# A change to a kernel

A Trainium2 kernel in raw Bass. Each change is traced through the code before it is run; then its result is given, and at the end why.

## The inputs

From the reference program:

~~~python
kernel_name = 'mk_vit_tower_d1_tok_img256_r4_719273'
~~~

The reference program's inputs, by name, type and shape:

~~~text
x: float32 [64, 1, 84, 84]
L0_tok_W: float32 [7, 64]
L0_tok_b: float32 [64]
L0_attn_Q: float32 [8, 32, 64]
L0_attn_K: float32 [8, 32, 64]
L0_attn_VO: float32 [8, 64, 64]
L0_ffn_gamma: float32 [64]
L0_ffn_beta: float32 [64]
L0_ffn_Wr: float32 [64, 8]
L0_ffn_br: float32 [8]
L0_ffn_W1: float32 [8, 64, 128]
L0_ffn_b1: float32 [8, 128]
L0_ffn_W2: float32 [8, 128, 64]
L0_ffn_b2: float32 [8, 64]
~~~

## The kernel

This version passes the check below. Parts that the changes do not touch are left out, as marked.

~~~python
import concourse.bass as bass
from concourse import mybir
from contextlib import ExitStack
F32 = mybir.dt.float32
F32R = mybir.dt.float32r
BF16 = mybir.dt.bfloat16
ALU = mybir.AluOpType
ACT = mybir.ActivationFunctionType
AX = mybir.AxisListType
IMGS, PX, T, D = 64, 84, 64, 64
GRID = 8
HEADS, R = 8, 32
EXPERTS, HID = 8, 128
HALVES, PAIRS = 2, 16
NPAIR = HALVES * PAIRS
GP = 4
GCOL = GP * 2 * T
NG = NPAIR // GP
TOK = IMGS * T
MAPS = 7
FROWS = 64
QCOL = 512
NQ = TOK // (2 * QCOL)
EPS = 1e-5
BIG = -3.0e38
MAGIC = 0x5F3759DF
I32 = mybir.dt.int32
BUSY = (3, 10, 9, 9)
X_BANKS = (0, 1, 2, 3, 5, 6, 7, 5)
def vit_block(nc, x, tok_w, tok_b, wq, wk, wvo, gamma, beta, wr, br, w1, b1, w2, b2,
              ops_c, square_c, pick_c, out):
    ctx = ExitStack()
    with ctx:
        def sb(name, shape, dt=F32):
            return ctx.enter_context(nc.sbuf_tensor(name, shape, dt))
        def sem(name):
            return ctx.enter_context(nc.semaphore(name))
# ... lines 38 to 70 left out
        xT = sb("xT", [128, TOK], F32R)
        xfT = sb("xfT", [128, TOK], F32R)
        mean = sb("mean", [128, 8 * NQ])
        var = sb("var", [128, 8 * NQ])
# ... lines 75 to 90 left out
        rs = sb("rs", [128, 2, HEADS])
        oT = sb("oT", [128, NPAIR * T])
        w1_s = sb("w1_s", [128, EXPERTS * HID])
        w1a = sb("w1a", [128, EXPERTS * HID], F32R)
        w1b = sb("w1b", [128, EXPERTS * HID], F32R)
        b1_s = sb("b1_s", [HID, EXPERTS])
        b1f = sb("b1f", [HID, EXPERTS])
        w2_s = sb("w2_s", [HID, EXPERTS, D])
        b2_s = sb("b2_s", [24, D])
        b2r = sb("b2r", [24, D])
        b2p = sb("b2p", [24, 3, D], BF16)
        wr_s = sb("wr_s", [128, EXPERTS])
        wrab = sb("wrab", [128, 2 * EXPERTS], F32R)
        br_s = sb("br_s", [128, EXPERTS])
        brf = sb("brf", [128, EXPERTS])
        lg = sb("lg", [128, 16, EXPERTS])
        lg2 = sb("lg2", [128, 16, EXPERTS])
        oh1 = sb("oh1", [128, 16, EXPERTS])
        oh2 = sb("oh2", [128, 16, EXPERTS])
        ca = sb("ca", [128, 16, EXPERTS])
        top1 = sb("top1", [128, 16])
        top2 = sb("top2", [128, 16])
        at = sb("at", [128, 16])
        lead = sb("lead", [128, 2, 16])
        g1 = sb("g1", [128, 16])
        g2 = sb("g2", [128, 16])
        gp = sb("gp", [128, 16, 3, EXPERTS], BF16)
        gT = sb("gT", [24, TOK], BF16)
        gTs = sb("gTs", [24, 2 * QCOL], BF16)
        banks = ctx.enter_context(nc.psum_tensor("banks", [128, 8, 512], F32))
        ps = [banks[:, b, :] for b in range(8)]
        VPB, TB, OB, SIDE = ps[4], ps[5], ps[6], ps[7]
        YB = ps[6]
        ld_x = [sem(f"ld_x{c}") for c in range(4)]
        ld_row, ld_con, ld_tok, ld_att, ld_ffn, ld_ffp = (sem(n) for n in ("ld_row", "ld_con", "ld_tok", "ld_att", "ld_ffn", "ld_ffp"))
        busy_sb = sem("busy_sb")
        zeroed, consts, wtok_sb, wprep, bias_mm, bias_sb = (sem(n) for n in ("zeroed", "consts", "wtok_sb", "wprep", "bias_mm", "bias_sb"))
        t0_mm, t0_act, t0_dve, t1_mm, t1_act, t1_dve = (sem(n) for n in ("t0_mm", "t0_act", "t0_dve", "t1_mm", "t1_act", "t1_dve"))
        ft_mm, ft_sb, mean_mm, h_mm, h_sb = (sem(n) for n in ("ft_mm", "ft_sb", "mean_mm", "h_mm", "h_sb"))
        qk_mm, qk_half, qk_sb = sem("qk_mm"), sem("qk_half"), sem("qk_sb")
        dve_step = sem("dve_step")
        centred, squared, normed, part1, part2 = (sem(n) for n in ("centred", "squared", "normed", "part1", "part2"))
        xt_mm, xt_act, xt_dve = sem("xt_mm"), sem("xt_act"), sem("xt_dve")
        x_mm, x_sb, prep_mm, prep_sb = sem("x_mm"), sem("x_sb"), sem("prep_mm"), sem("prep_sb")
        s_mm, mx_done, s_sub, e_done, sm_done, r_done, p_norm = (sem(n) for n in (
            "s_mm", "mx_done", "s_sub", "e_done", "sm_done", "r_done", "p_norm"))
        t_mm, t_sb, v_mm, v_sb, o_mm, o_sb = (sem(n) for n in ("t_mm", "t_sb", "v_mm", "v_sb", "o_mm", "o_sb"))
        side_mm, side_free = sem("side_mm"), sem("side_free")
        join_mm, join_sb, mean_sb, lg_sb, pool_step = (sem(n) for n in ("join_mm", "join_sb", "mean_sb", "lg_sb", "pool_step"))
        rstd_sb, gates_mm, gates_sb = sem("rstd_sb"), sem("gates_mm"), sem("gates_sb")
        lead_v, lead_t, gate_sp = sem("lead_v"), sem("lead_t"), sem("gate_sp")
        gts_sb, u_mm, g_mm, hid_sb, hw_sb, y_mm, y_sb, yt_mm, h_out, stored = (sem(n) for n in (
            "gts_sb", "u_mm", "g_mm", "hid_sb", "hw_sb", "y_mm", "y_sb", "yt_mm", "h_out", "stored"))
        block = ctx.enter_context(nc.Block())
        def halfs(t, f):
            return t[:, 2 * f:2 * f + 2].rearrange("p k a j e -> p (k a j) e")
        def centre(engine, f):
            c = slice(16 * f, 16 * f + 16)
            return engine.tensor_tensor(halfs(xc, f), halfs(h, f), mean[:, c].unsqueeze(2).to_broadcast([128, 16, D]), ALU.subtract)
        def apply(engine, f):
            c = slice(16 * f, 16 * f + 16)
            return engine.tensor_tensor(halfs(sq, f), halfs(xc, f), rstd[:, c].unsqueeze(2).to_broadcast([128, 16, D]), ALU.mult)
        def second_part(engine, f):
            c = slice(16 * f, 16 * f + 16)
            return engine.tensor_tensor(x12[:, c, 1, :], halfs(sq, f), x12[:, c, 0, :], ALU.subtract)
        def gates(engine, link, f):
            up = lambda ap: ap.unsqueeze(2).to_broadcast([128, 16, EXPERTS])
            engine.wait_ge(lead_t, f + 1)
            engine.tensor_scalar(g1[:, :], lead[:, 1, :], 0.5, 0.5, ALU.mult, ALU.add)
            link(engine.tensor_scalar(g2[:, :], lead[:, 1, :], -0.5, 0.5, ALU.mult, ALU.add))
            engine.tensor_tensor(oh1[:, :, :], oh1[:, :, :], up(g1[:, :]), ALU.mult)
            link(engine.tensor_tensor(oh2[:, :, :], oh2[:, :, :], up(g2[:, :]), ALU.mult))
            link(engine.tensor_tensor(oh1[:, :, :], oh1[:, :, :], oh2[:, :, :], ALU.add))
        def gate_parts(engine, link):
            link(engine.tensor_copy(gp[:, :, 0, :], oh1[:, :, :]))
            link(engine.tensor_tensor(oh2[:, :, :], oh1[:, :, :], gp[:, :, 0, :], ALU.subtract))
            link(engine.tensor_copy(gp[:, :, 1, :], oh2[:, :, :]))
            engine.tensor_tensor(gp[:, :, 2, :], oh2[:, :, :], gp[:, :, 1, :], ALU.subtract).then_inc(gate_sp, 1)
        def attention(slot, side):
            with slot.engine.Fori(0, NG // 4) as i:
                for q in range(2):
                    for p in range(GP):
                        slot(i * 2 + q, q, p, i * (2 * GP) + (q * GP + p), 2)
            for g in range(NG // 2, NG):
                for p in range(GP):
                    slot(g, g % 2, p, g * GP + p, min(2, NG - 1 - g))
                    side(0, (g - NG // 2) * GP + p)
        def feed_forward(step, side, before_loop=lambda: None):
            for k in range(NQ // 2):
                step(k, lambda n: side(1, 8 * k + n))
            before_loop()
            with step.engine.Fori(NQ // 2, NQ) as k:
                step(k, lambda n: None)
        def on(engine):
            def mark(f):
                f.engine = engine
                return f
            return mark
# ... lines 189 to 206 left out
        def _(pool):
# ... lines 208 to 222 left out
            steps = [0]
            def link(ins):
                steps[0] += 1
                ins.then_inc(pool_step, 1)
                pool.wait_ge(pool_step, steps[0])
            pool.wait_ge(ld_ffn, 16 * 4)
            pool.tensor_copy(pick[:, :, :], pick_f[:, :, :]).then_inc(wprep, 1)
            pool.wait_ge(ld_ffp, 16 * 11)
            link(pool.tensor_copy(b2p[:, 0, :], b2_s[:, :]))
            link(pool.tensor_tensor(b2r[:, :], b2_s[:, :], b2p[:, 0, :], ALU.subtract))
            link(pool.tensor_copy(b2p[:, 1, :], b2r[:, :]))
            pool.tensor_tensor(b2p[:, 2, :], b2r[:, :], b2p[:, 1, :], ALU.subtract).then_inc(wprep, 1)
            pool.wait_ge(mean_sb, 1)
            pool.wait_ge(h_sb, 2)
            centre(pool, 1).then_inc(centred, 1)
            def norm(n, b):
                pool.wait_ge(r_done, n + 1)
                pool.tensor_tensor(
                    pn[:, b, :].rearrange("p (q o u) -> p o q u", o=2, u=T),
                    ex[:, b, :].rearrange("p (o q u) -> p o q u", o=2, u=T),
                    rs[:, b, :].rearrange("p (o q) -> p o q", o=2).unsqueeze(3).to_broadcast([128, 2, 4, T]),
                    ALU.mult).then_inc(p_norm, 1)
            norm(0, 0)
            @on(pool)
            def slot(g, gb, p, n, left):
                if p < GP - 1 or left >= 1:
                    norm(n + 1, (p + 1) % 2)
# ... lines 250 to 259 left out
        def _(act):
# ... lines 261 to 267 left out
            for c in (1, 3):
                act.wait_ge(t0_mm, c + 1)
                act.activation(t0[:, 4 * c:4 * c + 4, :].rearrange("p m w -> p (m w)"), ps[c][:, 0:4 * PX], ACT.Copy).then_inc(t0_act, 1)
            for c in (1, 3):
                act.wait_ge(t1_mm, c + 1)
                act.activation(t1[:, :, 4 * c:4 * c + 4, :].rearrange("w r m i -> w m r i"),
                               ps[4 + c][0:PX, :].rearrange("w (m r i) -> w m r i", m=4, i=GRID), ACT.Copy).then_inc(t1_act, 1)
            def residual(f):
                for a in range(2):
                    act.wait_ge(h_mm, 2 * f + a + 1)
                    if f == 0:
                        act.wait_ge(centred, a + 1)
                    act.activation(h[:, 2 * f:2 * f + 2, a, :, :], ps[2 + 2 * f + a][:, :].rearrange("p (q j e) -> p q j e", q=2, e=D),
                                   ACT.Copy).then_inc(h_sb, 1)
            def squares(f, count):
                act.wait_ge(centred, count)
                act.activation(halfs(sq, f), halfs(xc, f), ACT.Square).then_inc(squared, 1)
            def first_part(f, count):
                act.wait_ge(normed, count)
                act.activation(x12[:, 16 * f:16 * f + 16, 0, :].bitcast(F32R), halfs(sq, f), ACT.Copy).then_inc(part1, 1)
            def xt_out(c):
                act.wait_ge(xt_mm, c + 1)
                f, q, a = c // 4, (c // 2) % 2, c % 2
                act.activation(
                    xT[:, :].rearrange("p (f m a j i) -> p f a j m i", f=2, m=PAIRS, a=2, i=GRID)[:, f, a, 4 * q:4 * q + 4],
                    ps[X_BANKS[c]][:, :].rearrange("p (j m i) -> p j m i", j=4, i=GRID), ACT.Copy).then_inc(xt_act, 1)
            squares(0, 2)
            residual(1)
            residual(0)
            act.wait_ge(qk_mm, 1)
            act.activation(qk1[:, :], ps[6][:, :], ACT.Copy, scale=1.0 / 8.0).then_inc(qk_half, 1)
            squares(1, 3)
            first_part(0, 1)
            xt_out(1)
            xt_out(3)
            def x_twice(g, gb):
                act.wait_ge(x_mm, g + 1)
                act.activation(xd[:, gb, :], SIDE[:, :], ACT.Copy).then_inc(x_sb, 1)
            def prep(k, gb, q, bank=VPB):
                act.wait_ge(prep_mm, k + 1)
                act.activation(gq[:, gb, q, :], bank[:, :], ACT.Copy).then_inc(prep_sb, 1)
            def exps(n, b):
                act.wait_ge(s_sub, n + 1)
                act.activation(ex[:, b, :], sc[:, b, :], ACT.Exp).then_inc(e_done, 1)
            def values(n, b):
                act.wait_ge(v_mm, n + 1)
                act.activation(vv[:, b].rearrange("p a q e -> p (a q e)"), VPB[:, :], ACT.Copy).then_inc(v_sb, 1)
            x_twice(0, 0)
            for k in range(6):
# ... lines 317 to 325 left out
            def slot(g, gb, p, n, left):
                act.wait_ge(t_mm, n + 1)
                act.activation(pT[:, p % 2, :], TB[:, :], ACT.Copy).then_inc(t_sb, 1)
                if p == 0 and left >= 1:
                    x_twice(g + 1, 1 - gb)
                if p < GP - 1 or left >= 1:
                    values(n + 1, (p + 1) % 2)
                if isinstance(n, int):
                    between(0, n - NPAIR // 2)
                if p < 2 and left >= 1:
                    prep(n + 6, 1 - gb, p + 2)
                if p >= 2 and left >= 2:
                    prep(n + 6, gb, p - 2)
                if p < 2 or left >= 1:
                    exps(n + 2, p % 2)
                if p == GP - 1:
                    act.wait_ge(o_mm, g + 1)
                    act.activation(
                        oT[:, :].rearrange("p (j c) -> p j c", j=GRID)[:, :, bass.ds(g * (GP * GRID), GP * GRID)].rearrange("p j (m i) -> p j m i", i=GRID),
                        OB[:, 0:GP * T].rearrange("p (m j i) -> p j m i", m=GP, j=GRID), ACT.Copy).then_inc(o_sb, 1)
            def input_out(f, c):
                act.wait_ge(side_mm, 6 * f + 1 + c)
                act.activation(xfT[:, f * 2048 + c * 512:f * 2048 + c * 512 + 512], SIDE[:, :], ACT.Copy).then_inc(side_free, 1)
            def lead_out(f):
                act.wait_ge(lead_v, f + 1)
                act.activation(lead[:, 1, :], lead[:, 0, :], ACT.Tanh, scale=0.5).then_inc(lead_t, 1)
            def gates_out(f):
                act.wait_ge(side_mm, 6 * f + 6)
                act.activation(gT[:, f * 2048:f * 2048 + 1024], SIDE[0:24, :].bitcast(BF16), ACT.Copy).then_inc(side_free, 1)
            def side(f, step):
                if step == (2, 1)[f]:
                    squares(f, 4 + f)
                if f == 1 and step == 5:
                    first_part(1, 4)
                first = (6, 7)[f]
                if first <= step < first + 4:
                    input_out(f, step - first)
                if f == 1 and step == 13:
                    lead_out(1)
                if f == 0 and step == 14:
                    gates_out(0)
                if f == 0 and step == 15:
                    units(0, 0)
                if f == 1 and step == 15:
                    gates_out(1)
            def between(f, step):
                if step == 5:
                    first_part(0, 3)
                if step == 13:
                    lead_out(0)
            def units(k, n):
                for a in range(2):
                    b = 2 * (n % 2) + a
                    act.wait_ge(u_mm, k * 16 + (2 * n + a + 1))
                    act.activation(hid[:, b, :], ps[b][:, :], ACT.Gelu, bias=b1f[:, n:n + 1]).then_inc(hid_sb, 1)
            attention(slot, side)
            @on(act)
            def step(k, side):
                for n in range(EXPERTS):
                    if n or not (isinstance(k, int) and k == 0):
                        units(k, n)
                    side(n)
                act.wait_ge(y_mm, k * 8 + 8)
                act.activation(yT[:, :], YB[:, :], ACT.Copy).then_inc(y_sb, 1)
            feed_forward(step, side)
        @block.vector
        def _(dve):
            steps = [0]
            def link(ins):
                steps[0] += 1
                ins.then_inc(dve_step, 1)
                dve.wait_ge(dve_step, steps[0])
            def rsqrt(y, v, half_v, t, first, last):
                if first == 0:
                    dve.tensor_scalar(half_v, v, -0.5, None, ALU.mult)
                    link(dve.tensor_scalar(y.bitcast(I32), v.bitcast(I32), 1, None, ALU.logical_shift_right))
                    link(dve.tensor_scalar(y.bitcast(I32), y.bitcast(I32), -1.0, float(MAGIC), ALU.mult, ALU.add))
                for _ in range(first, last):
                    link(dve.tensor_tensor(t, y, y, ALU.mult))
                    link(dve.tensor_tensor(t, t, half_v, ALU.mult))
                    link(dve.scalar_tensor_tensor(y, t, 1.5, y, op0=ALU.add, op1=ALU.mult))
            def weights(part):
                if part == 0:
                    dve.wait_ge(ld_ffn, 16 * 4)
                    dve.wait_ge(ld_ffp, 16 * 11)
                    link(dve.tensor_scalar(w1a[:, :], w1_s[:, :], gam[:, :], None, ALU.mult))
                    dve.scalar_tensor_tensor(w1b[:, :], w1_s[:, :], gam[:, :], w1a[:, :].bitcast(F32),
                                             op0=ALU.mult, op1=ALU.subtract).then_inc(wprep, 1)
                if part == 1:
                    link(dve.tensor_scalar(wrab[:, 0:EXPERTS], wr_s[:, :], gam[:, :], None, ALU.mult))
                    dve.scalar_tensor_tensor(wrab[:, EXPERTS:2 * EXPERTS], wr_s[:, :], gam[:, :], wrab[:, 0:EXPERTS].bitcast(F32),
                                             op0=ALU.mult, op1=ALU.subtract).then_inc(wprep, 1)
                if part == 2:
                    dve.wait_ge(bias_mm, 1)
                    dve.tensor_tensor(b1f[:, :], b1_s[:, :], ps[7][:, 128:136], ALU.add).then_inc(bias_sb, 1)
                    dve.tensor_tensor(brf[:, :], br_s[:, :], ps[7][:, 136:144], ALU.add).then_inc(bias_sb, 1)
            dve.memset(busy[:, :], 1.0).then_inc(busy_sb, 1)
            dve.wait_ge(ld_con, 16)
            dve.tensor_copy(identb[:, :], ident[:, :]).then_inc(consts, 1)
            dve.tensor_copy(fold[:, :], fold_f[:, :]).then_inc(consts, 1)
            dve.wait_ge(ld_tok, 64)
            link(dve.reduce_sum(wavg[:, :], wrep[:, :], axis=AX.X))
            link(dve.tensor_scalar(wavg[:, :], wavg[:, :], 1.0 / D, None, ALU.mult))
            dve.tensor_scalar(wmean[:, :], mask[:, :], wavg[:, :], None, ALU.mult).then_inc(wtok_sb, 1)
            dve.tensor_tensor(wtok[:, :, :], wrep[:, :].unsqueeze(1).to_broadcast([128, GRID, D]),
                              mask[:, :].unsqueeze(2).to_broadcast([128, GRID, D]), ALU.mult).then_inc(wtok_sb, 1)
            for c in (0, 2):
                dve.wait_ge(t0_mm, c + 1)
                dve.tensor_copy(t0[:, 4 * c:4 * c + 4, :].rearrange("p m w -> p (m w)"), ps[c][:, 0:4 * PX]).then_inc(t0_dve, 1)
            for c in (0, 2):
# ... lines 436 to 446 left out
            for a in range(2):
                    dve.wait_ge(h_mm, a + 1)
                    for q in range(2):
                        k = q
                        ins = dve.tensor_tensor(
                            xc[:, k, a, :, :], ps[2 + a][:, 256 * q:256 * q + 256].rearrange("p (j e) -> p j e", j=4),
                            mean[:, 8 * k + 4 * a:8 * k + 4 * a + 4].unsqueeze(2).to_broadcast([128, 4, D]), ALU.subtract)
                    ins.then_inc(centred, 1)
            def scale(f, count, one_eps, eps):
                c = slice(16 * f, 16 * f + 16)
                dve.wait_ge(squared, count)
                link(dve.reduce_sum(var[:, c], halfs(sq, f), axis=AX.X))
                link(dve.tensor_scalar(var[:, c], var[:, c], one_eps / D, eps, ALU.mult, ALU.add))
            def newton(f, first=0, last=3):
                c = slice(16 * f, 16 * f + 16)
                rsqrt(rstd[:, c], var[:, c], hvar[:, c], tmp[:, c], first, last)
            def xt_out(c):
                dve.wait_ge(xt_mm, c + 1)
                f, q, a = c // 4, (c // 2) % 2, c % 2
                dve.tensor_copy(
                    xT[:, :].rearrange("p (f m a j i) -> p f a j m i", f=2, m=PAIRS, a=2, i=GRID)[:, f, a, 4 * q:4 * q + 4],
                    ps[X_BANKS[c]][:, :].rearrange("p (j m i) -> p j m i", j=4, i=GRID)).then_inc(xt_dve, 1)
# ... lines 469 to 475 left out
            dve.scalar_tensor_tensor(qk2[:, :], ps[6][:, :], 1.0 / 8.0, qk1[:, :].bitcast(F32),
                                     op0=ALU.mult, op1=ALU.subtract).then_inc(qk_sb, 1)
            xt_out(0)
            xt_out(2)
            weights(2)
            newton(1)
            apply(dve, 1).then_inc(normed, 1)
            def less_max(n, b):
                dve.wait_ge(s_mm, n + 1)
                raw = banks[:, 2 * b:2 * b + 2, 0:256].rearrange("p o (q u) -> p o q u", u=T)
                peak = mx[:, b, :].rearrange("p (o q) -> p o q", o=2)
                dve.reduce_max(peak, raw, axis=AX.X).then_inc(mx_done, 1)
                dve.wait_ge(mx_done, n + 1)
                dve.tensor_tensor(sc[:, b, :].rearrange("p (o q u) -> p o q u", o=2, u=T), raw,
                                  peak.unsqueeze(3).to_broadcast([128, 2, 4, T]), ALU.subtract).then_inc(s_sub, 1)
            def sums(n, b):
                dve.wait_ge(e_done, n + 1)
                dve.reduce_sum(sm[:, b, :], ex[:, b, :].rearrange("p (h u) -> p h u", u=T), axis=AX.X).then_inc(sm_done, 1)
                dve.wait_ge(sm_done, n + 1)
                dve.reciprocal(rs[:, b, :], sm[:, b, :]).then_inc(r_done, 1)
# ... lines 496 to 503 left out
            def slot(g, gb, p, n, left):
                if p < GP - 1 or left >= 1:
                    sums(n + 1, (p + 1) % 2)
                if isinstance(n, int):
                    between(n - NPAIR // 2)
                if p < 2 or left >= 1:
                    less_max(n + 2, p % 2)
            def largest(src, onehot, top):
                link(dve.reduce_max(top[:, :], src[:, :, :], axis=AX.X))
                link(dve.tensor_tensor(onehot[:, :, :], src[:, :, :], top[:, :].unsqueeze(2).to_broadcast([128, 16, EXPERTS]), ALU.is_equal))
            def first_of(onehot):
                link(dve.tensor_tensor(ca[:, :, :], onehot[:, :, :], rev[:, :].unsqueeze(1).to_broadcast([128, 16, EXPERTS]), ALU.mult))
                link(dve.reduce_max(at[:, :], ca[:, :, :], axis=AX.X))
                link(dve.tensor_tensor(onehot[:, :, :], ca[:, :, :], at[:, :].unsqueeze(2).to_broadcast([128, 16, EXPERTS]), ALU.is_equal))
            def join(f, q):
                k = 2 * f + q
                bank = SIDE if f == 0 else ps[4 + q]
                dve.wait_ge(join_mm, k + 1)
                hk = h[:, k].rearrange("p a j e -> p j a e")
                dve.tensor_tensor(hk, hk, bank[:, :].rearrange("p (j a e) -> p j a e", j=4, e=D), ALU.add).then_inc(join_sb, 1)
            def means(f):
                c = slice(16 * f, 16 * f + 16)
                dve.wait_ge(join_sb, 2 * f + 2)
                link(dve.reduce_sum(mean[:, c], halfs(h, f), axis=AX.X))
                dve.tensor_scalar(mean[:, c], mean[:, c], 1.0 / D, None, ALU.mult).then_inc(mean_sb, 1)
            def gates_out(f):
                dve.wait_ge(gates_mm, f + 1)
                dve.tensor_copy(gT[:, f * 2048 + 1024:f * 2048 + 2048], (YB, SIDE)[f][0:24, :].bitcast(BF16)).then_inc(gates_sb, 1)
            def variance(f):
                scale(f, 3 + f, 1.0 + EPS, EPS * EPS)
            def top_one(f):
                dve.wait_ge(side_mm, 6 * f + 5)
                E3 = [128, 16, EXPERTS]
                two = SIDE[:, 0:256].rearrange("p (s c n) -> p s c n", c=2, n=EXPERTS)
                link(dve.tensor_tensor(lg[:, :, :], two[:, :, 0, :], brf[:, :].unsqueeze(1).to_broadcast(E3), ALU.add))
                dve.tensor_tensor(lg[:, :, :], lg[:, :, :], two[:, :, 1, :], ALU.add).then_inc(lg_sb, 1)
                dve.wait_ge(lg_sb, f + 1)
                largest(lg, oh1, top1)
            def top_two():
                link(dve.scalar_tensor_tensor(lg2[:, :, :], oh1[:, :, :], BIG, lg[:, :, :], op0=ALU.mult, op1=ALU.add))
                largest(lg2, oh2, top2)
            def lead_of():
                first_of(oh2)
                dve.tensor_tensor(lead[:, 0, :], top1[:, :], top2[:, :], ALU.subtract).then_inc(lead_v, 1)
            def between(step):
                if step == 1:
                    join(0, 1)
                if step == 2:
                    dve.wait_ge(mean_sb, 2)
                    centre(dve, 0).then_inc(centred, 1)
                if step == 3:
                    variance(0)
# ... lines 556 to 558 left out
                    top_one(0)
                if step == 12:
                    top_two()
                if step == 14:
                    gate_parts(dve, link)
            def side(f, step):
                if f == 0:
                    if step == 0:
                        join(0, 0)
                    if step == 1:
                        means(0)
                    if step == 3:
                        newton(0, 0, 1)
                    if step == 4:
                        apply(dve, 0).then_inc(normed, 1)
                    if step == 5:
                        dve.wait_ge(part1, 3)
                        second_part(dve, 0).then_inc(part2, 1)
                    if step in (7, 8):
                        weights(step - 7)
                    if step == 11:
                        first_of(oh1)
                    if step == 12:
                        lead_of()
                    if step == 13:
                        gates(dve, link, 0)
                else:
                    if step == 1:
                        variance(1)
                    if step == 2:
                        newton(1, 0, 1)
                    if step == 3:
                        newton(1, 1, 3)
                        dve.sem_inc(rstd_sb, 1)
                    if step == 11:
                        top_one(1)
                        first_of(oh1)
                    if step == 12:
                        top_two()
                        lead_of()
            attention(slot, side)
            def result(k, done):
                dve.wait_ge(yt_mm, done)
                hk = h[:, :, :, :, :].rearrange("p k a j e -> p (k a j e)")[:, bass.ds(k * 512, 512)].rearrange(
                    "p (a j e) -> p j a e", a=2, e=D)
                dve.tensor_tensor(hk, hk, ps[7][:, :].rearrange("p (j a e) -> p j a e", j=4, e=D), ALU.add).then_inc(h_out, 1)
            def stage(k):
                dve.tensor_copy(gTs[:, :], gT[:, bass.ds(k * (2 * QCOL), 2 * QCOL)]).then_inc(gts_sb, 1)
            dve.wait_ge(side_free, 5)
            stage(0)
            join(1, 0)
# ... lines 610 to 613 left out
            def step(k, side):
                if not (isinstance(k, int) and k == 0):
                    dve.wait_ge(y_mm, k * 8)
                    if isinstance(k, int):
                        dve.wait_ge(gates_sb, 1)
                    stage(k)
                for n in range(EXPERTS):
                    for a in range(2):
# ... lines 622 to 624 left out
                        if n >= 2:
                            dve.wait_ge(y_mm, k * 8 + (n - 1))
                        dve.tensor_tensor(hw[:, b, :], hid[:, b, :], ps[4 + a][:, :], ALU.mult).then_inc(hw_sb, 1)
                    if n == 0 and not (isinstance(k, int) and k == 0):
                        result(k - 1, k)
                    side(n)
            def second_gates():
                gates_out(1)
                dve.wait_ge(side_free, 10)
                dve.wait_ge(gates_sb, 2)
            feed_forward(step, side, second_gates)
            result(NQ - 1, NQ)
        @block.tensor
        def _(pe):
            def keep_busy(count, bank=ps[7]):
                for _ in range(count):
                    pe.matmul(bank[:, :], busy[:, :], busy[:, :].unsqueeze(1).to_broadcast([128, 4, 128]), start=True, stop=True)
            pe.wait_ge(busy_sb, 1)
            pe.wait_ge(ld_row, 16)
            for c in range(4):
# ... lines 645 to 667 left out
            for m in range(4):
                f, a = m // 2, m % 2
                last = pe.matmul(ps[6 * f][:, 8 * a:8 * a + 8], feat[64 * f:64 * f + 64, 128 * a:128 * a + 128],
                                 wmean[64 * f:64 * f + 64, :], start=True, stop=True)
            last.then_inc(mean_mm, 1)
            for m in range(4):
                f, a = m // 2, m % 2
                pe.matmul(ps[2 + m][:, :], feat[64 * f:64 * f + 64, 128 * a:128 * a + 128],
                          wtok[64 * f:64 * f + 64, :, :].rearrange("k j e -> k (j e)"), start=True, stop=True).then_inc(h_mm, 1)
            pe.wait_ge(ld_att, 80)
            pe.wait_ge(mean_sb, 1)
            for hd in range(HEADS):
                last = pe.matmul(ps[6][:, hd * D:(hd + 1) * D], k_s[:, hd, :, :], q_s[:, hd, :], start=True, stop=True)
            last.then_inc(qk_mm, 1)
            keep_busy(BUSY[1])
            pe.wait_ge(ld_ffn, 16 * 4)
            pe.wait_ge(ld_ffp, 16 * 11)
            for n in range(EXPERTS):
                pe.matmul(ps[7][:, 128 + n:129 + n], w1_s[0:D, n * HID:(n + 1) * HID], bet[0:D, :], start=True, stop=True)
            pe.matmul(ps[7][:, 136:144], bet[0:D, :].to_broadcast([D, 128]), wr_s[0:D, :], start=True, stop=True).then_inc(bias_mm, 1)
            def x_turned(c):
                bank = ps[X_BANKS[c]]
                for j in range(4):
                    last = pe.transpose(bank[:, 128 * j:128 * j + 128], x12[:, 4 * c + j, :, :].rearrange("p a e -> p (a e)"), ident[:, :])
                last.then_inc(xt_mm, 1)
            pe.wait_ge(h_sb, 4)
# ... lines 694 to 700 left out
            def x_twice(g):
                pe.matmul(SIDE[:, :], fold[:, :], xT[:, bass.ds(g * GCOL, GCOL)], start=True, stop=True).then_inc(x_mm, 1)
            def prep(g, q, bank=VPB):
                cols = xT[:, bass.ds(g * GCOL, GCOL)]
                w = slice(128 * q, 128 * q + 128)
                pe.matmul(bank[:, :], qk1[:, w], cols, start=True, stop=False)
                pe.matmul(bank[:, :], qk2[:, w], cols, start=False, stop=True).then_inc(prep_mm, 1)
            def scores(n, gb, p, b):
                for o, a in ((0, 0), (1, 1), (1, 0), (0, 1)):
                    t0 = 128 * p + 64 * a
                    last = pe.matmul(banks[64 * a:64 * a + 64, 2 * b + o, 0:256], xd[64 * o:64 * o + 64, gb, t0:t0 + 64],
                                     gq[64 * o:64 * o + 64, gb, :, t0:t0 + 64], start=True, stop=True)
                last.then_inc(s_mm, 1)
            def values(n, gb, p):
                for a in range(2):
                    for o in range(2):
                        t0 = 128 * p + 64 * a
                        last = pe.matmul(VPB[64 * o:64 * o + 64, 256 * a:256 * a + 256], xd[64 * o:64 * o + 64, gb, t0:t0 + 64],
                                         vo[64 * o:64 * o + 64, :, :].rearrange("p q e -> p (q e)"), start=True, stop=True)
                last.then_inc(v_mm, 1)
            pe.wait_ge(bias_sb, 2)
# ... lines 722 to 742 left out
            def slot(g, gb, p, n, left):
                total = NPAIR
                if isinstance(n, int):
                    pe.wait_ge(prep_sb, min(n + 6, total))
                else:
                    pe.wait_ge(prep_sb, n + 6)
                if p == 2 and left >= 1:
                    pe.wait_ge(x_sb, g + 2)
                pe.wait_ge(v_sb, n + 1)
# ... lines 752 to 754 left out
                last.then_inc(t_mm, 1)
                if isinstance(n, int) and n == NPAIR // 2 + 1:
                    outputs(0, 1)
                if p == 0 and left >= 1:
                    if isinstance(n, int) and n > NPAIR // 2:
                        pe.wait_ge(join_sb, 2)
                        if n - NPAIR // 2 == 8:
                            pe.wait_ge(side_free, 2)
                    x_twice(g + 1)
                if p < GP - 1:
                    values(n + 1, gb, p + 1)
                elif left >= 1:
                    values(n + 1, 1 - gb, 0)
                if p < 2:
                    scores(n + 2, gb, p + 2, p % 2)
                elif left >= 1:
                    scores(n + 2, 1 - gb, p - 2, p % 2)
                if (p < 2 and left >= 1) or left >= 2:
                    pe.wait_ge(v_sb, n + 2)
                    prep(g + 1 if p < 2 else g + 2, (p + 2) % 4)
                pe.wait_ge(t_sb, n + 1)
                for q in range(4):
                    for a in range(2):
                        last = pe.matmul(OB[64 * a:64 * a + 64, T * p:T * p + T], vv[:, p % 2, a, q, :],
                                         pT[:, p % 2, 128 * q + 64 * a:128 * q + 64 * a + 64], start=q == 0, stop=q == 3)
                if p == GP - 1:
                    last.then_inc(o_mm, 1)
            def outputs(f, q):
                if f == 0 and q == 0:
                    pe.wait_ge(x_sb, NG // 2 + 2)
                if q == 0:
                    pe.wait_ge(o_sb, 4 * f + 4)
                if f == 0 and q == 1:
                    pe.wait_ge(join_sb, 1)
                bank = SIDE if f == 0 else ps[4 + q]
                for j in range(4):
                    c = 256 * (4 * q + j) + 128 * f
                    last = pe.transpose(bank[:, 128 * j:128 * j + 128], oT[:, c:c + 128], ident[:, :])
                last.then_inc(join_mm, 1)
            def gates_turned(f, c):
                bank = YB if f == 0 and c == 1 else SIDE
                if c == 0:
                    pe.wait_ge(gate_sp, f + 1)
                    pe.wait_ge(lg_sb, f + 1)
                elif f == 1:
                    pe.wait_ge(side_free, 10)
                for s in range(8):
                    last = pe.transpose(bank[0:24, :].bitcast(BF16)[:, 128 * s:128 * s + 128],
                                        gp[:, 8 * c + s, :, :].rearrange("p c n -> p (c n)"), identb[:, :])
                last.then_inc((side_mm, gates_mm)[c], 1)
            def input_turned(f, c):
                if c == 0:
                    pe.wait_ge(part2, 3 + f)
                if f == 0 and c == 2:
                    pe.wait_ge(x_sb, NG)
                if f == 1 and c == 2:
                    pe.wait_ge(h_out, 1)
                if 5 * f + c:
                    pe.wait_ge(side_free, 5 * f + c)
                for j in range(4):
                    last = pe.transpose(SIDE[:, 128 * j:128 * j + 128],
                                        x12[:, 16 * f + 4 * c + j, :, :].rearrange("p a e -> p (a e)"), ident[:, :])
                last.then_inc(side_mm, 1)
            def logits(f):
                if f == 0:
                    pe.wait_ge(wprep, 4)
                pe.wait_ge(side_free, 5 * f + 4)
                for s in range(16):
                    t = f * 2048 + 128 * s
                    last = pe.matmul(SIDE[:, 16 * s:16 * s + 16], xfT[:, t:t + 128], wrab[:, :], start=True, stop=True)
                last.then_inc(side_mm, 1)
            def hidden(k, n):
                for a in range(2):
                    b = 2 * (n % 2) + a
                    if n >= 2:
                        pe.wait_ge(hid_sb, k * 16 + (2 * (n - 2) + a + 1))
                    cols = xfT[:, bass.ds(k * (2 * QCOL) + a * QCOL, QCOL)]
                    pe.matmul(ps[b][:, :], w1a[:, n * HID:(n + 1) * HID], cols, start=True, stop=False)
                    pe.matmul(ps[b][:, :], w1b[:, n * HID:(n + 1) * HID], cols, start=False, stop=True).then_inc(u_mm, 1)
            def side(f, step):
                if f == 0 and step == 0:
                    outputs(0, 0)
                if 6 <= step < 10:
                    input_turned(f, step - 6)
                if step == 10:
                    logits(f)
                if f == 0 and step == 14:
                    gates_turned(0, 0)
                if f == 0 and step >= 14:
                    hidden(0, step - 14)
                if f == 1 and step == 14:
                    gates_turned(1, 0)
            attention(slot, side)
            @on(pe)
            def step(k, side):
                def spread(n):
                    for a in range(2):
                        if n >= 1:
                            pe.wait_ge(hw_sb, k * 16 + (2 * (n - 1) + a + 1))
                        pe.matmul(ps[4 + a][:, :], pick[:, n, :], gTs[:, a * QCOL:(a + 1) * QCOL], start=True, stop=True).then_inc(g_mm, 1)
                first = isinstance(k, int) and k == 0
                if not first:
                    hidden(k, 0)
                pe.wait_ge(gts_sb, k + 1)
                if first:
                    pe.wait_ge(join_sb, 4)
                spread(0)
                if first:
                    pe.wait_ge(gates_sb, 1)
                else:
                    hidden(k, 1)
                    turned(k)
# ... lines 867 to 881 left out
            def turned(done):
                pe.wait_ge(y_sb, done)
                if isinstance(done, int) and done == 1:
                    pe.wait_ge(side_free, 7)
                for j in range(4):
                    last = pe.transpose(ps[7][:, 128 * j:128 * j + 128], yT[:, 128 * j:128 * j + 128], ident[:, :])
                last.then_inc(yt_mm, 1)
# ... lines 889 to 893 left out
def _half_size(n):
    import numpy as np
    lo, hi = np.zeros((n // 2, n)), np.zeros((n // 2, n))
    for i in range(n // 2):
        lo[i, 2 * i] = lo[i, 2 * i + 1] = hi[i, 2 * i] = 0.7071067811865476
        hi[i, 2 * i + 1] = -0.7071067811865476
    return lo, hi
def _resize(n, m):
    import numpy as np
    at = (np.arange(m) + 0.5) * n / m - 0.5
    w = np.maximum(0.0, 1.0 - np.abs(at[:, None] - np.arange(n)[None]) * m / n)
    return w / w.sum(1, keepdims=True)
def _constants():
    import numpy as np
# ... lines 908 to 920 left out
    rev = np.tile(EXPERTS - np.arange(EXPERTS), (128, 1))
    fold = np.tile(np.eye(D), (2, 2))
    mask, one = np.zeros((2, FROWS, GRID)), np.zeros((2, FROWS, 1))
    mask[:, :MAPS * GRID] = np.tile(np.eye(GRID), (MAPS, 1))
# ... lines 925 to 931 left out
_INS = ['x', 'L0_tok_W', 'L0_tok_b', 'L0_attn_Q', 'L0_attn_K', 'L0_attn_VO', 'L0_ffn_gamma', 'L0_ffn_beta', 'L0_ffn_Wr',
        'L0_ffn_br', 'L0_ffn_W1', 'L0_ffn_b1', 'L0_ffn_W2', 'L0_ffn_b2']
_CONST = ['ops', 'square', 'pick']
def kernel(**inputs):
# ... lines 936 to 942 left out
    for name, a in given:
        arrays[f"in_{name}_dram"] = a
        args.append(nc.dram_tensor(f"in_{name}_dram", a.shape, _mybir.dt.from_np(a.dtype), kind="ExternalInput").ap())
    args.append(nc.dram_tensor("out_dram", (IMGS, T, D), _mybir.dt.float32, kind="ExternalOutput").ap())
# ... lines 947 to 950 left out
~~~

## The check

Each version is built for the chip and then run in the instruction-level simulator with its race detector on. The run must end, and the outputs must be finite and agree with the reference within bounds. A version can fail by a data race, a semaphore race, a deadlock, NaN or inf, wrong values, a read of memory that it has not written, or a refusal by the build. The simulator fills memory that was never written with NaN and refuses most reads of bytes that still belong to an earlier tile. The race detector takes semaphore waits and drains, with what follows from them, as order. Queue order serves between TensorE's matmuls and transposes, except in the row-tile case below; on another engine it does not order a compute instruction's write after an earlier compute instruction's read, whatever the distance. It also counts as data races, when nothing orders them, two engines on one PSUM bank and 32-partition quadrant, reads included; two matmuls from different row tiles of one tiling mode into one bank and quadrant; and two Pool instructions in which different Q7 cores both read or both write the same 16 partitions, the cores being counted from each operand's start partition. A wait on an engine's compute instruction covers its earlier compute instructions. Most reads of SBUF or PSUM bytes last written under another tensor's name are refused, padding included.

## Change 1, to the kernel above

~~~diff
--- before.py
+++ after.py
@@ -108,6 +108,7 @@
         oh1 = sb("oh1", [128, 16, EXPERTS])
         oh2 = sb("oh2", [128, 16, EXPERTS])
         ca = sb("ca", [128, 16, EXPERTS])
+        lp = sb("lp", [128, 256])
         top1 = sb("top1", [128, 16])
         top2 = sb("top2", [128, 16])
         at = sb("at", [128, 16])
@@ -123,7 +124,7 @@
         YB = ps[6]
         ld_x = [sem(f"ld_x{c}") for c in range(4)]
         ld_row, ld_con, ld_tok, ld_att, ld_ffn, ld_ffp = (sem(n) for n in ("ld_row", "ld_con", "ld_tok", "ld_att", "ld_ffn", "ld_ffp"))
-        busy_sb = sem("busy_sb")
+        busy_sb, wr_sb, lp_mm, lp_sb = sem("busy_sb"), sem("wr_sb"), sem("lp_mm"), sem("lp_sb")
         zeroed, consts, wtok_sb, wprep, bias_mm, bias_sb = (sem(n) for n in ("zeroed", "consts", "wtok_sb", "wprep", "bias_mm", "bias_sb"))
         t0_mm, t0_act, t0_dve, t1_mm, t1_act, t1_dve = (sem(n) for n in ("t0_mm", "t0_act", "t0_dve", "t1_mm", "t1_act", "t1_dve"))
         ft_mm, ft_sb, mean_mm, h_mm, h_sb = (sem(n) for n in ("ft_mm", "ft_sb", "mean_mm", "h_mm", "h_sb"))
@@ -344,13 +345,13 @@
                         oT[:, :].rearrange("p (j c) -> p j c", j=GRID)[:, :, bass.ds(g * (GP * GRID), GP * GRID)].rearrange("p j (m i) -> p j m i", i=GRID),
                         OB[:, 0:GP * T].rearrange("p (m j i) -> p j m i", m=GP, j=GRID), ACT.Copy).then_inc(o_sb, 1)
             def input_out(f, c):
-                act.wait_ge(side_mm, 6 * f + 1 + c)
+                act.wait_ge(side_mm, 5 * f + 1 + c)
                 act.activation(xfT[:, f * 2048 + c * 512:f * 2048 + c * 512 + 512], SIDE[:, :], ACT.Copy).then_inc(side_free, 1)
             def lead_out(f):
                 act.wait_ge(lead_v, f + 1)
                 act.activation(lead[:, 1, :], lead[:, 0, :], ACT.Tanh, scale=0.5).then_inc(lead_t, 1)
             def gates_out(f):
-                act.wait_ge(side_mm, 6 * f + 6)
+                act.wait_ge(side_mm, 6 * f + 5)
                 act.activation(gT[:, f * 2048:f * 2048 + 1024], SIDE[0:24, :].bitcast(BF16), ACT.Copy).then_inc(side_free, 1)
             def side(f, step):
                 if step == (2, 1)[f]:
@@ -360,6 +361,9 @@
                 first = (6, 7)[f]
                 if first <= step < first + 4:
                     input_out(f, step - first)
+                if f == 0 and step == 10:
+                    act.wait_ge(lp_mm, 1)
+                    act.activation(lp[:, :], OB[:, 256:512], ACT.Copy).then_inc(lp_sb, 1)
                 if f == 1 and step == 13:
                     lead_out(1)
                 if f == 0 and step == 14:
@@ -414,7 +418,7 @@
                 if part == 1:
                     link(dve.tensor_scalar(wrab[:, 0:EXPERTS], wr_s[:, :], gam[:, :], None, ALU.mult))
                     dve.scalar_tensor_tensor(wrab[:, EXPERTS:2 * EXPERTS], wr_s[:, :], gam[:, :], wrab[:, 0:EXPERTS].bitcast(F32),
-                                             op0=ALU.mult, op1=ALU.subtract).then_inc(wprep, 1)
+                                             op0=ALU.mult, op1=ALU.subtract).then_inc(wr_sb, 1)
                 if part == 2:
                     dve.wait_ge(bias_mm, 1)
                     dve.tensor_tensor(b1f[:, :], b1_s[:, :], ps[7][:, 128:136], ALU.add).then_inc(bias_sb, 1)
@@ -532,9 +536,12 @@
             def variance(f):
                 scale(f, 3 + f, 1.0 + EPS, EPS * EPS)
             def top_one(f):
-                dve.wait_ge(side_mm, 6 * f + 5)
+                if f == 0:
+                    dve.wait_ge(lp_sb, 1)
+                else:
+                    dve.wait_ge(side_mm, 5 + 5)
                 E3 = [128, 16, EXPERTS]
-                two = SIDE[:, 0:256].rearrange("p (s c n) -> p s c n", c=2, n=EXPERTS)
+                two = (lp[:, :], SIDE[:, 0:256])[f].rearrange("p (s c n) -> p s c n", c=2, n=EXPERTS)
                 link(dve.tensor_tensor(lg[:, :, :], two[:, :, 0, :], brf[:, :].unsqueeze(1).to_broadcast(E3), ALU.add))
                 dve.tensor_tensor(lg[:, :, :], lg[:, :, :], two[:, :, 1, :], ALU.add).then_inc(lg_sb, 1)
                 dve.wait_ge(lg_sb, f + 1)
@@ -574,8 +581,8 @@
                     if step == 5:
                         dve.wait_ge(part1, 3)
                         second_part(dve, 0).then_inc(part2, 1)
-                    if step in (7, 8):
-                        weights(step - 7)
+                    if step in (6, 7):
+                        weights(7 - step)
                     if step == 11:
                         first_of(oh1)
                     if step == 12:
@@ -815,14 +822,17 @@
                     last = pe.transpose(SIDE[:, 128 * j:128 * j + 128],
                                         x12[:, 16 * f + 4 * c + j, :, :].rearrange("p a e -> p (a e)"), ident[:, :])
                 last.then_inc(side_mm, 1)
-            def logits(f):
-                if f == 0:
-                    pe.wait_ge(wprep, 4)
-                pe.wait_ge(side_free, 5 * f + 4)
-                for s in range(16):
+            def logits(f, first, last):
+                bank = OB[:, 256:512] if f == 0 else SIDE[:, 0:256]
+                if first == 0:
+                    pe.wait_ge(wr_sb, 1)
+                for s in range(first, last):
+                    if s % 4 == 0:
+                        pe.wait_ge(side_free, (4 + f) * f + s // 4 + 1)
                     t = f * 2048 + 128 * s
-                    last = pe.matmul(SIDE[:, 16 * s:16 * s + 16], xfT[:, t:t + 128], wrab[:, :], start=True, stop=True)
-                last.then_inc(side_mm, 1)
+                    ins = pe.matmul(bank[:, 16 * s:16 * s + 16], xfT[:, t:t + 128], wrab[:, :], start=True, stop=True)
+                if last == 16:
+                    ins.then_inc((lp_mm, side_mm)[f], 1)
             def hidden(k, n):
                 for a in range(2):
                     b = 2 * (n % 2) + a
@@ -836,10 +846,14 @@
                     outputs(0, 0)
                 if 6 <= step < 10:
                     input_turned(f, step - 6)
-                if step == 10:
-                    logits(f)
+                if f == 0 and 7 <= step < 11:
+                    logits(0, 4 * step - 28, 4 * step - 24)
+                if f == 1 and step == 10:
+                    logits(1, 0, 16)
                 if f == 0 and step == 14:
                     gates_turned(0, 0)
+                if f == 0 and step == 14:
+                    pe.wait_ge(wprep, 3)
                 if f == 0 and step >= 14:
                     hidden(0, step - 14)
                 if f == 1 and step == 14:
~~~

### Trace

1. Hunks in order.
- New SBUF `lp` [128,256] F32, 1 KiB per partition.
- New semaphores `wr_sb`, `lp_mm`, `lp_sb`.
- ACT `input_out` waits `side_mm` 5f+1+c (was 6f+1+c); `gates_out` waits 6f+5 (was 6f+6).
- ACT `side(0,10)` waits `lp_mm` 1 and copies `OB[:, 256:512]` to `lp`, incrementing `lp_sb`.
- DVE `weights(1)` increments `wr_sb` instead of `wprep`.
- DVE `top_one(0)` waits `lp_sb` and reads `lp`; `top_one(1)` waits `side_mm` 10 and reads SIDE.
- DVE runs `weights(1)` at step 6 and `weights(0)` at step 7.
- PE `logits` takes a range and targets OB (bank 6) columns 256:512 for f=0 or SIDE (bank 7) for f=1. Its `side_free` wait is now per four tiles.
- PE `side` issues the f=0 logits at steps 7 to 10, and waits `wprep` 3 at step 14.

2. `side_mm` counts. For f=0, `input_turned` gives 1..4 and `gates_turned(0,0)` gives 5; the logits now use `lp_mm`. For f=1, inputs give 6..9, logits 10, gates 11. ACT waits 1..4 and then 5 for f=0, 6..9 and then 11 for f=1; DVE waits 10. All agree with the increments.

3. `wprep` and `wr_sb`. Pool increments `wprep` twice (`pick`, `b2p`) and `weights(0)` once, making 3, so the wait for 3 before `hidden(0, 0)` covers `w1a` and `w1b`. `wr_sb` comes from DVE `side(0,6)`, after `wrab` is complete, since the second half's instruction carries the increment and the first half is linked. Does `weights(1)` lose its load waits by running before `weights(0)`? It reads `wr_s` and `gam`, whose wait (`ld_ffp`) stands in part 0. DVE `weights(2)` ran earlier behind `bias_mm`, and PE reached `bias_mm` only after `pe.wait_ge(ld_ffn, 16 * 4)` and `pe.wait_ge(ld_ffp, 16 * 11)`. That chain supplies the order.

4. Which slots do the f=0 logits follow? NG=8 and GP=4, so the unrolled part has g=4..7 and step = (g-4)*4+p. Step 7 is g=5, p=3, n=23; step 8 is n=24, p=0; step 10 is n=26, p=2. `logits(0, 4*step-28, 4*step-24)` covers tiles 0..3, 4..7, 8..11 and 12..15. The waits on `side_free` are 1, 2, 3 and 4, each matching the piece of `xfT` that it reads.

5. Step 7 against the output copy from OB. PE in slot 23 writes `OB[64a.., 64*3:64*4]`, and since p == GP-1 the last matmul does `last.then_inc(o_mm, 1)`, making 6. ACT in slot 23 does `act.wait_ge(o_mm, g + 1)` (6), then reads `OB[:, 0:GP * T]` into `oT`, incrementing `o_sb`. PE next enters `side(0,7)`: `input_turned(0,1)` waits `side_free` 1 and transposes into SIDE; then `logits(0,0,4)` waits `wr_sb` 1 and `side_free` 1 and writes OB columns 256..319 on all 128 partitions.

6. Does any of those waits cover ACT's copy of slot 23? `side_free` 1 is `input_out(0,0)`, issued in ACT `side(0,6)`, just after slot 22 and before the slot-23 copy. The last ACT tick PE took in slot 23 is `t_sb` 24, from the first instruction of ACT slot 23, also before the copy. `wr_sb` is a DVE increment from its step 6, and DVE takes nothing from ACT's later copy. PE has no wait on `o_sb` here; `outputs(0, 0)` waited only 4. Therefore the ACT read of bank 6 and the PE write of bank 6 both start from `o_mm` with nothing between them. The columns are disjoint, but the PSUM notes in the Trainium skill make the hazard bank × quadrant, reads included, and warn that colliding reads return wrong data. All four quadrants are touched by both.

7. The later OB pieces. At step 8, `side_free` 2 comes from `input_out(0,1)` in ACT side 7, after the `oT` copy, so tiles 4..7 are ordered. The `lp` copy in ACT side 10 follows `lp_mm`; PE's next OB write, in slot 27, follows `t_sb` 28, which ACT issues after that copy. DVE does not touch OB here. The `start=True` of the logits clears bank 6's bits only between closed accumulation groups, because each slot's four q matmuls end with stop before side runs; no partial sum is harmed.

8. `logits(1, 0, 16)`: the old wait was `5 * f + 4` = 9 before the first tile. Now the wait is (4+1)*1 + s//4 + 1: 6 for s=0, 7 for s=4, 8 for s=8, 9 for s=12. `input_turned(1,3)` at PE step 9 waited `side_free` 8 and filled SIDE with the fourth input piece. That piece is read by ACT `input_out(1,3)` at ACT step 10 (`first` = 7), which makes `side_free` 9. At PE step 10, tiles 0..11 need only 6, 7 and 8, all already met, so `SIDE[:, 0:192]` can be overwritten before or during that copy.

9. Can the feed-forward flow close this? ACT runs `units(1,2)` before its side step 10, so `hid_sb` or a `hw_sb` derived from those units does not include `input_out(1,3)`. Part of PE's `step` is left out, so this second finding rests on the printed semaphores; the one in step 6 lies wholly in printed lines.

10. Hang check. DVE's `top_one(0)` now depends on ACT side 10, after ACT slot 26. The guard that places it inside `between` is left out and cannot be judged. ACT side 10 itself needs `lp_mm`, which PE gives after `side_free` 4 from ACT side 9: no cycle in those lines.

11. `lp` is fully written under its own name before DVE reads it: 16 tiles × 16 columns fill OB 256:512, and the ACT copy ends before `lp_sb`. All operands are legal: ACT reads PSUM, DVE reads SBUF, PE writes fp32 PSUM.

12. Weighing. The unordered pair on bank 6 after slot 23 is certain and met first; the SIDE overwrite at f=1 is a second race and could also spoil `xfT`. The race detector should be expected to report a PSUM conflict between ACT's `oT` copy and PE's first logits.

Verdict before the run: it fails with a data race (chance of passing: 4 in 100).

### Result

The version failed with a data race.

~~~text
PsumBankConflict: PSUM bank conflict (core 0): Activation READ(banks) and the earlier PE WRITE(banks) both use PSUM bank 6, partitions 0-31, and nothing orders them: the earlier instruction is PE instruction #723 and engine Activation is only synchronized with PE instructions through #715.
Prior Instruction I-2194 :  PE Matmult out=[dt.float32@banks_set+3376:[[4096, 128], [1, 16]]] in=[dt.float32r@wrab_set:[[16, 128], [1, 16]], dt.float32r@xfT_set+384:[[4096, 128], [1, 128]]] start_tensor_calc=True stop_tensor_calc=True tile_size=(128, 128) tile_position=(0, 0) 
Current Instruction I-475 : ACT Activation wait:S[o_mm]>=6 out=[dt.float32@oT_set+160:[[2048, 128], [256, 8], [1, 32]]] in=[dt.float32@banks_set+3072:[[4096, 128], [8, 8], [64, 4], [1, 8]], 0, 1, 0] func=ActivationFunctionType.Copy  update:S[o_sb]++1
~~~

## Trying a fix

Step 6: `o_mm` 6 and `oT` +160 mark group 5's copy; PE #723 is tile 3, offset 3376 being bank 6 column 304. PE needs `o_sb` 6. Step 8 names the same slip: `logits(1, 0, 16)` needs `side_free` 9 before its first tile.

~~~diff
--- before.py
+++ after.py
@@ -827,7 +827,8 @@
                 if first == 0:
                     pe.wait_ge(wr_sb, 1)
+                    pe.wait_ge(o_sb, 6)
                 for s in range(first, last):
                     if s % 4 == 0:
-                        pe.wait_ge(side_free, (4 + f) * f + s // 4 + 1)
+                        pe.wait_ge(side_free, 9 if f else s // 4 + 1)
                     t = f * 2048 + 128 * s
                     ins = pe.matmul(bank[:, 16 * s:16 * s + 16], xfT[:, t:t + 128], wrab[:, :], start=True, stop=True)
~~~

`o_sb` 6 follows the copy that reads bank 6, and PE has issued all that ACT's printed slot 23 needs before it waits, so no cycle shows. `side_free` 9 restores the order after `input_out(1, 3)`. The remaining risk is the left-out guard of `top_one(0)`: at step 10 it would deadlock, because ACT's `exps(28)` precedes the `lp` copy; step 11 is likely and safe. Chance of passing: 87 in 100.

The patched version passed the check.

The run passed, so the race on bank 6 is gone. The `side_free` 9 line passed beside it and was not tested alone; the patched version was not run on a chip. This cures the fault and keeps the change. By the printed lines, issuing tiles 0 to 3 at step 8 together with tiles 4 to 7, behind `side_free` 2, would also order them; that was not run. The forecast guessed at the left-out guard of `top_one(0)`.

## Why change 1 failed

The deciding rule is in the check's text and on the PSUM page of the Trainium skill: two engines on one bank and quadrant must be ordered, reads included, even when their columns are disjoint. Before the change the logits went to `SIDE`, another bank than ACT's `OB` copy reads. The page reports hardware errors and wrong reads measured on trn2, so on the chip the run can end with an error and wrong data whenever the two overlap (not run).

The trace in hindsight. The forecast was right, and steps 5 and 6 decided it. One detail of step 6 is inexact: "The last ACT tick PE took in slot 23 is `t_sb` 24". PE also waits there for `v_sb` 25, which ACT's `values(24)` gives later than `t_sb` 24 but still ahead of the copy, so the conclusion stands. Step 8's second fault is not named by the message. By the printed waits it is likely real, though part of PE's `step` is left out; the patched version waits for 9 before the first tile and does not have it. Step 9 rested on left-out lines of PE's `step`, and no run shown settles it. Step 10 left the guard of `top_one(0)` open; the patched version, with `lp_mm` and the `lp` copy where the change put them, ran without a hang.

To carry over. When results move into spare columns of a PSUM bank that another engine uses, check that the producer's writes are ordered with every access by that engine to the same bank and 32-partition quadrants, not just to the same columns. When one wait before a loop is split by piece, check that the wait before the first piece still covers another engine's last access to the destination bank in the same quadrants.
